# A change to a kernel

A Trainium2 kernel in Tile for eight cores. Each change is traced through the code before it is run; then its result is given, and at the end why.

## The inputs

From the reference program:

~~~python
kernel_name = 'mk_conv_preact_d1_conv_nchw256_8b64b0'
def setup_float32(seed: int = 0):
    np.random.seed(seed)
    _w = jnp.asarray
    def _rec_inputs():
        import jax
        import jax.numpy as jnp
        _gk = jax.random.key(0)
        x = 7.22e-05 + 1 * jax.random.normal(jax.random.fold_in(_gk, 1), (32, 256, 32, 32), jnp.float32)
        return x
    x = _rec_inputs()
    def _L0_conv_setup():
        import jax, jax.numpy as jnp
        import numpy as np
        N_HEADS = 8
        EMBED_C = 256
        OUT_C = 256
        MASK_CENTER = True
        def _to_multihead(t):
            B, C, S = t.shape
            return jnp.transpose(t.reshape(B, N_HEADS, C // N_HEADS, S), (0, 1, 3, 2))
        key = jax.random.key(0)
        ks = jax.random.split(key, 5)
        B, C, H, W = (32, 256, 32, 32)
        x = jax.random.normal(ks[0], (B, C, H, W), dtype=jnp.float32)
        s = 1.0 / np.sqrt(C)
        q_w = jax.random.normal(ks[1], (EMBED_C, C), dtype=jnp.float32) * s
        q_b = jax.random.normal(ks[2], (EMBED_C,), dtype=jnp.float32) * s
        kv_w = jax.random.normal(ks[3], (EMBED_C + OUT_C, C), dtype=jnp.float32) * s
        kv_b = jax.random.normal(ks[4], (EMBED_C + OUT_C,), dtype=jnp.float32) * s
        return {'x': x, 'q_w': q_w, 'q_b': q_b, 'kv_w': kv_w, 'kv_b': kv_b}
    _L0_conv_all = _L0_conv_setup()
    _L0_conv_in = {k: v for k, v in _L0_conv_all.items() if k in ('q_w', 'q_b', 'kv_w', 'kv_b', )}
    del _L0_conv_all
    return {
        "x": x,
        "L0_conv_q_w": _L0_conv_in["q_w"],
        "L0_conv_q_b": _L0_conv_in["q_b"],
        "L0_conv_kv_w": _L0_conv_in["kv_w"],
        "L0_conv_kv_b": _L0_conv_in["kv_b"],
    }
def setup_inputs():
    return {k: jnp.asarray(v).astype(jnp.bfloat16) for k, v in setup_float32(0).items()}
~~~

## The kernel

This version passes the check below.

~~~python
import concourse.bass as bass
import concourse.tile as tile
from concourse import mybir
BF = mybir.dt.bfloat16
F32 = mybir.dt.float32
ALU = mybir.AluOpType
ACTF = mybir.ActivationFunctionType
def input_shard_spec():
    return {"x": (("core_a", "core_b", "hbm"), None, None, None)}
def kernel(tc, ins, outs):
    nc = tc.nc
    x = ins["x"]
    out = outs[0]
    NI = x.shape[0]
    S = 1024
    CH = 256
    NC = S // CH
    xv = x[:, :, :, :].rearrange("b (t p) h w -> b p t (h w)", p=128)
    ov = out[:, :, :, :].rearrange("(r b) (t p) h w -> b t p r (h w)", b=NI, p=128)
    scale = 1.0 / float(32.0) ** 0.5
    from contextlib import ExitStack
    with ExitStack() as es:
        cpool = es.enter_context(tc.sbuf_pool(name="const", bufs=1))
        rpool = es.enter_context(tc.sbuf_pool(name="recv", bufs=1))
        xpool = es.enter_context(tc.sbuf_pool(name="x", bufs=1))
        qkv = es.enter_context(tc.sbuf_pool(name="qkv", bufs=2))
        ppool = es.enter_context(tc.sbuf_pool(name="p", bufs=7))
        wk = es.enter_context(tc.sbuf_pool(name="wk", bufs=2))
        sps = es.enter_context(tc.psum_pool(name="sps", bufs=3))
        ops = es.enter_context(tc.psum_pool(name="ops", bufs=2))
        recv = [[rpool.tile([128, 8, S], BF, name=f"rv{b}_{t}") for t in range(2)] for b in range(NI)]
        cc = es.enter_context(
            tc.collective(
                replica_groups=[list(range(8))],
                shared_outs=[recv[b][t][:] for b in range(NI) for t in range(2)],
                sems=2 * NI - 1 + NC,
            )
        )
        xt = []
        for b in range(NI):
            xt.append(xpool.tile([128, 2, S], BF, name=f"x{b}"))
        nc.sync.dma_start(out=xt[0][:, 0, :], in_=xv[0][:, 0, :])
        nc.scalar.dma_start(out=xt[0][:, 1, :], in_=xv[0][:, 1, :])
        wq = ppool.tile([128, 2, 256], BF, name="wq", tag="pt")
        nc.sync.dma_start(out=wq[:], in_=ins["L0_conv_q_w"][:, :].rearrange("(t p) c -> p t c", p=128))
        wkv = ppool.tile([128, 4, 256], BF, name="wkv", tag="pt")
        nc.sync.dma_start(out=wkv[:], in_=ins["L0_conv_kv_w"][:, :].rearrange("(t p) c -> p t c", p=128))
        bqk = cpool.tile([128, 4], BF, name="bqk")
        nc.sync.dma_start(out=bqk[:, 0:2], in_=ins["L0_conv_q_b"][:].rearrange("(t p) -> p t", p=128))
        nc.sync.dma_start(out=bqk[:, 2:4], in_=ins["L0_conv_kv_b"][0:256].rearrange("(t p) -> p t", p=128))
        bv1 = cpool.tile([1, 256], BF, name="bv1")
        nc.sync.dma_start(out=bv1[:], in_=ins["L0_conv_kv_b"][256:512].rearrange("(o c) -> o c", o=1))
        for b in range(1, NI):
            nc.sync.dma_start(out=xt[b][:], in_=xv[b])
        ones = cpool.tile([128, 128], BF, name="ones")
        nc.vector.memset(ones[:], 1.0)
        ident = cpool.tile([128, 128], BF, name="ident")
        nc.gpsimd.affine_select(out=ident[:], in_=ones[:, :128], pattern=[[-1, 128]], compare_op=ALU.is_equal,
                                fill=0.0, base=0, channel_multiplier=1)
        gtmp = cpool.tile([128, 128], F32, name="gtmp")
        nc.vector.memset(gtmp[:], 0.125)
        gmat = cpool.tile([128, 128], F32, name="gmat")
        nc.gpsimd.affine_select(out=gmat[:], in_=gtmp[:], pattern=[[-8, 16], [0, 8]], compare_op=ALU.is_ge,
                                fill=0.0, base=0, channel_multiplier=1)
        nc.gpsimd.affine_select(out=gmat[:], in_=gmat[:], pattern=[[8, 16], [0, 8]], compare_op=ALU.is_ge,
                                fill=0.0, base=7, channel_multiplier=-1)
        dsel = cpool.tile([128, NC, 32], BF, name="dsel")
        nc.vector.memset(dsel[:], 0.0)
        for c in range(NC):
            nc.vector.memset(dsel[:, c, c : c + 1], 1.0)
        rsel = cpool.tile([128, NC, 4, 32], BF, name="rsel")
        for c in range(NC):
            nc.gpsimd.affine_select(out=rsel[:, c], in_=ones[:, :128].rearrange("p (a b) -> p a b", a=4),
                                    pattern=[[-32, 4], [0, 32]], compare_op=ALU.is_equal,
                                    fill=0.0, base=-c, channel_multiplier=1)
        dinit = cpool.tile([128, CH], F32, name="dinit")
        nc.vector.memset(dinit[:], 1.0)
        for c in range(NC):
            lo = 1 if c == 0 else 0
            nc.gpsimd.affine_select(out=dinit[:, lo:],
                                    in_=dinit[:, lo:], pattern=[[0, CH - lo]], compare_op=ALU.not_equal,
                                    fill=0.0, base=-c, channel_multiplier=1)
            for h in range(1, 4):
                nc.gpsimd.affine_select(out=dinit[:, lo:], in_=dinit[:, lo:], pattern=[[0, CH - lo]],
                                        compare_op=ALU.not_equal, fill=0.0, base=-(c + 32 * h), channel_multiplier=1)
        neghalf = cpool.tile([128, 2], F32, name="neghalf")
        nc.vector.memset(neghalf[:], -0.5)
        wT = cpool.tile([128, 2, 768], BF, name="wT")
        for ct in range(2):
            tp = sps.tile([128, 768], BF, name="tp", tag="S")
            for o in range(6):
                src = wq[:, o, ct * 128 : ct * 128 + 128] if o < 2 else wkv[:, o - 2, ct * 128 : ct * 128 + 128]
                nc.tensor.transpose(tp[:, o * 128 : o * 128 + 128], src, ident[:])
            nc.vector.tensor_copy(wT[:, ct, :], tp[:])
        bvb = cpool.tile([128, 2, 256], BF, name="bvb")
        bp = sps.tile([128, 256], F32, name="bp", tag="S")
        nc.tensor.matmul(bp[:], lhsT=ones[0:1, 0:128], rhs=bv1[:], start=True, stop=True)
        for j in range(2):
            nc.vector.tensor_copy(bvb[:, j, :], bp[:])
        dones = cpool.tile([128, 32], BF, name="dones")
        nc.vector.memset(dones[:], 1.0)
        st_img = {}
        def norm_parts(b):
            D = {"done": set()}
            st_img[b] = D
            def alloc():
                D["stats"] = wk.tile([128, 2, 2, 6], F32, name="stats")
                D["mv"] = wk.tile([128, 2, 2], F32, name="mv")
                D["q"] = [qkv.tile([128, S], BF, name=f"q{t}") for t in range(2)]
                D["k"] = [qkv.tile([128, S], BF, name=f"k{t}") for t in range(2)]
                D["v"] = qkv.tile([128, 8, 256], BF, name="v")
            def st(t, k):
                def f():
                    if t == 0 and k == 0:
                        alloc()
                    nc.vector.bn_stats(D["stats"][:, t, k, :], xt[b][:, t, k * 512 : k * 512 + 512])
                    if k == 1:
                        nc.vector.bn_aggr(D["mv"][:, t, :], D["stats"][:, t, :, :])
                return f
            def chain_a():
                mv = D["mv"]
                sq = wk.tile([128, 2], F32, name="sq")
                nc.vector.tensor_tensor(sq[:], mv[:, :, 0], mv[:, :, 0], ALU.mult)
                nc.vector.scalar_tensor_tensor(mv[:, :, 1], mv[:, :, 1], 1e-5, sq[:], ALU.add, ALU.add)
            def chain_b():
                mv = D["mv"]
                gp = aux()
                nc.tensor.matmul(gp[:, 0:4], lhsT=gmat[:], rhs=mv[:].rearrange("p a b -> p (a b)"), start=True, stop=True)
                gs = wk.tile([128, 2, 2], F32, name="gs")
                D["gs"] = gs
                nc.vector.tensor_copy(gs[:].rearrange("p a b -> p (a b)"), gp[:, 0:4])
                sq2 = wk.tile([128, 2], F32, name="sq2")
                nc.vector.tensor_tensor(sq2[:], gs[:, :, 0], gs[:, :, 0], ALU.mult)
                var = wk.tile([128, 2], F32, name="var")
                nc.vector.tensor_tensor(var[:], gs[:, :, 1], sq2[:], ALU.subtract)
                nc.vector.tensor_scalar(var[:], var[:], 1e-5, None, ALU.max)
                rstd = wk.tile([128, 2], F32, name="rstd")
                D["rstd"] = rstd
                nc.gpsimd.tensor_tensor(rstd[:], var[:], neghalf[:], ALU.pow)
            def xn(n):
                def f():
                    if n == 0:
                        D["nmr"] = wk.tile([128, 2], F32, name="nmr")
                        nc.vector.scalar_tensor_tensor(D["nmr"][:], D["gs"][:, :, 0], -1.0, D["rstd"][:], ALU.mult, ALU.mult)
                        D["xn"] = qkv.tile([128, 2, S], BF, name="xn", bufs=1)
                    sl = slice(n * 512, n * 512 + 512)
                    for t in range(2):
                        nc.vector.tensor_scalar(D["xn"][:, t, sl], xt[b][:, t, sl], D["rstd"][:, t : t + 1],
                                                D["nmr"][:, t : t + 1], ALU.mult, ALU.add)
                return f
            return [st(0, 0), st(0, 1), st(1, 0), st(1, 1), chain_a, chain_b, xn(0), xn(1)]
        def aux():
            return ops.tile([128, 512], F32, name="aux", tag="od")
        def qk(b, which, t, n, eng="v"):
            def f():
                D = st_img[b]
                D["done"].add(("qk"[which], t, n))
                dst = D["q" if which == 0 else "k"][t]
                pp = aux()
                o = which * 256 + t * 128
                sl = slice(n * 512, n * 512 + 512)
                for ct in range(2):
                    nc.tensor.matmul(pp[:], lhsT=wT[:, ct, o : o + 128], rhs=D["xn"][:, ct, sl],
                                     start=(ct == 0), stop=(ct == 1))
                bias = bqk[:, which * 2 + t : which * 2 + t + 1]
                if eng == "v":
                    nc.vector.tensor_scalar(dst[:, sl], pp[:], bias, None, ALU.add)
                else:
                    nc.scalar.activation(dst[:, sl], pp[:], ACTF.Identity, bias=bias)
            return f
        def vv(b, m):
            def f():
                D = st_img[b]
                D["done"].add(("v", m))
                pp = aux()
                for n in range(2):
                    kb = 2 * m + n
                    for ct in range(2):
                        nc.tensor.matmul(pp[:, n * 256 : n * 256 + 256], lhsT=D["xn"][:, ct, kb * 128 : kb * 128 + 128],
                                         rhs=wT[:, ct, 512:768], start=(ct == 0), stop=(ct == 1))
                nc.vector.tensor_tensor(D["v"][:, 2 * m : 2 * m + 2, :], pp[:].rearrange("p (a b) -> p a b", a=2),
                                        bvb[:], ALU.add)
            return f
        def emit_S(b, t, c, j):
            D = st_img[b]
            assert {("k", t, (2 * j + 1) // 4), ("q", t, c // 2)} <= D["done"], (b, t, c, j, D["done"])
            Q, K = D["q"][t], D["k"][t]
            diag = j == c
            w = 384 if diag else 512
            pts = []
            for g in range(2):
                sp = sps.tile([128, 2, 512], F32, name="sp", tag="S")
                for i in range(2):
                    for u in range(2):
                        h = 2 * g + u
                        kb = 2 * j + i
                        r = slice(32 * h, 32 * h + 32)
                        lo, off = (256, 128) if diag and i == 1 else (i * 256, 0)
                        nc.tensor.matmul(sp[:, u, lo : lo + CH - off], lhsT=K[r, kb * 128 : kb * 128 + 128],
                                         rhs=Q[r, c * CH + off : c * CH + CH], start=True, stop=True)
                pt = ppool.tile([128, 2, 512], BF, name="pt")
                nc.scalar.activation(pt[:, :, :w], sp[:, :, :w], ACTF.Exp, scale=scale)
                if diag:
                    v = pt[:].rearrange("p u (i f) -> p u i f", i=2)[:, :, :, :128]
                    nc.gpsimd.affine_select(out=v, in_=v, pattern=[[0, 2], [0, 2], [1, 128]], compare_op=ALU.is_ge,
                                            fill=0.0, base=-1, channel_multiplier=-1)
                pts.append(pt)
            return pts
        cur = {}
        vq, pq, oq = [], [], []
        def emit_PV(slot, pts, now):
            b, t, c, j, first, last, direct = slot
            D = st_img[b]
            assert ("v", j) in D["done"], (b, t, c, j)
            V = D["v"]
            if first:
                cur["od"] = ops.tile([128, 2, CH], F32, name="od", tag="od")
            od = cur["od"]
            diag = j == c
            for kind in range(2):
                for i in range(2):
                    for h in range(4):
                        r = slice(32 * h, 32 * h + 32)
                        if kind == 0:
                            lhsT = V[:, 2 * j + i, 128 * t + 32 * h : 128 * t + 32 * h + 32]
                        else:
                            lhsT = dones[:] if direct else dsel[:, c, :]
                        lo, off = (256, 128) if diag and i == 1 else (i * 256, 0)
                        nc.tensor.matmul(od[r, kind, off:], lhsT=lhsT, rhs=pts[h // 2][:, h % 2, lo : lo + CH - off],
                                         start=(first and kind == 0 and i == 0), stop=(last and kind == 1 and i == 1),
                                         skip_group_check=True, tile_position=(0, 32 * h))
            if not last:
                return
            if direct:
                sl = slice(c * CH, c * CH + CH)
                rd = wk.tile([128, CH], F32, name="rd", tag="rec")
                if c == 0:
                    nc.vector.tensor_scalar(od[:, 1, 0:1], od[:, 1, 0:1], 1.0, None, ALU.add)
                nc.vector.reciprocal(rd[:], od[:, 1, :])
                at = wk.tile([128, CH], BF, name="atd", tag="recb")
                nc.vector.tensor_tensor(at[:], od[:, 0, :], rd[:], ALU.mult)
                ot = wk.tile([128, CH], BF, name="otd", tag="dsb")
                nc.vector.tensor_tensor(ot[:], at[:], xt[b][:, t, sl], ALU.add)
                sem = cc.sems[2 * b + t + c]
                dst = recv[b][t][:, :, sl]
                inc = cc.remote_dma_broadcast_einops(dst, ot[:], remote_sem=sem, repeat="R p f -> S p R f")
                cc.wait_inc(sem, inc, acquire=[dst])
                nc.sync.dma_start(out=ov[b, t][:, :, sl], in_=dst)
                return
            if c == 0:
                D["o", t] = wk.tile([128, NC, CH], BF, name="osb")
                D["d", t] = wk.tile([128, CH], F32, name="dsb")
            osb, dsb = D["o", t], D["d", t]
            nc.vector.tensor_copy(osb[:, c, :], od[:, 0, :])
            nc.vector.tensor_tensor(dsb[:], od[:, 1, :], dinit[:] if c == 0 else dsb[:], ALU.add)
            if c == NC - 1:
                G = {}
                def rcp(n):
                    def f():
                        if n == 0:
                            G["rec"] = wk.tile([128, CH], F32, name="rec")
                            G["recb"] = wk.tile([128, CH], BF, name="recb")
                        sl = slice(n * 128, n * 128 + 128)
                        nc.vector.reciprocal(G["rec"][:, sl], dsb[:, sl])
                        nc.vector.tensor_copy(G["recb"][:, sl], G["rec"][:, sl])
                    return f
                def rpb(n):
                    def f():
                        rp = aux()
                        for i in range(2):
                            nc.tensor.matmul(rp[:, i * 256 : i * 256 + 256],
                                             lhsT=rsel[:, 2 * n + i].rearrange("p a b -> p (a b)"),
                                             rhs=G["recb"][:], start=True, stop=True)
                        o2 = osb[:, 2 * n : 2 * n + 2, :].rearrange("p c f -> p (c f)")
                        nc.vector.tensor_tensor(o2, o2, rp[:], ALU.mult)
                        sl = slice(n * 512, n * 512 + 512)
                        nc.gpsimd.tensor_tensor(o2, o2, xt[b][:, t, sl], ALU.add)
                    return f
                def send():
                    sem = cc.sems[2 * b + t]
                    inc = cc.remote_dma_broadcast_einops(recv[b][t][:], osb[:].rearrange("p c f -> p (c f)"), remote_sem=sem,
                                                         repeat="R p f -> S p R f")
                    cc.wait_inc(sem, inc, acquire=[recv[b][t][:]])
                    nc.sync.dma_start(out=ov[b, t], in_=recv[b][t][:])
                vq[0:0] = [(now + 1, rcp(0), 1.0), (now + 1, rcp(1), 1.0)]
                pq[0:0] = [(now + 4, rpb(0), 0.6), (now + 5, rpb(1), 0.6)]
                oq.append((now + 7, send))
        E = mybir.EngineType
        es.enter_context(tc.manual_schedule(engines={E.PE, E.DVE, E.Activation, E.Pool}))
        slots = []
        for b in range(NI):
            for t in range(2):
                direct = b == NI - 1 and t == 1
                for c in range(NC - 1, -1, -1) if direct else range(NC):
                    order = [c] + list(range(c))
                    for n, j in enumerate(order):
                        slots.append((b, t, c, j, n == 0, n == len(order) - 1, direct))
        parts = norm_parts(0)
        for f in parts[:7]:
            f()
        qk(0, 1, 0, 0)()
        qk(0, 0, 0, 0, "a")()
        extra = {0: [parts[7], vv(0, 0)], 1: [qk(0, 1, 0, 1)], 2: [qk(0, 0, 0, 1), vv(0, 1)], 3: [vv(0, 2)]}
        pq.append((4, vv(0, 3), 0.6))
        pq.extend([(5, qk(0, 1 - i % 2, 1, i // 2), 0.66) for i in range(4)])
        def plan(b, at):
            p = norm_parts(b)
            units = [qk(b, 1, 0, 0), qk(b, 0, 0, 0), vv(b, 0), qk(b, 1, 0, 1), qk(b, 0, 0, 1), vv(b, 1), vv(b, 2),
                     vv(b, 3), qk(b, 1, 1, 0), qk(b, 0, 1, 0), qk(b, 1, 1, 1), qk(b, 0, 1, 1)]
            def after_a():
                p[4]()
                pq.insert(0, (clock[0] + 2, after_b, 0.4))
            def after_b():
                p[5]()
                vq.insert(0, (clock[0] + 1, p[6], 0.5))
                vq.insert(1, (clock[0] + 1, last_xn, 0.5))
            def last_xn():
                p[7]()
                pq.extend([(clock[0] + 1, f, 0.65) for f in units])
            vq.extend([(at + i, f, 0.7) for i, f in enumerate(p[:4])])
            vq.append((at + 4, after_a, 0.2))
        LAG = 2
        pend = []
        load, clock = [0.0], [0]
        def pump(n, used):
            clock[0] = n
            load[0] = max(0.0, load[0] + used - 1.8)
            def take(q):
                for e in q:
                    if e[0] <= n:
                        q.remove(e)
                        e[1]()
                        load[0] += e[2] if len(e) > 2 else 0.0
                        return True
                return False
            if load[0] < 1.5:
                take(pq)
            while load[0] < 0.9 and take(vq):
                pass
            while take(oq):
                pass
        n = 0
        for slot in slots + [None] * LAG:
            if slot is not None:
                if n % 20 == (4 if n < 20 else 1) and n // 20 + 1 < NI:
                    plan(n // 20 + 1, n)
                b, t, c, j = slot[:4]
                pend.append((slot, emit_S(b, t, c, j)))
            used = 0.0
            if len(pend) > LAG or slot is None:
                sl = pend.pop(0)
                emit_PV(*sl, n)
                used = 0.67 if sl[0][5] else 0.0
            for f in extra.get(n, []):
                f()
            pump(n, used)
            n += 1
        while pq or vq or oq:
            pump(n, 0.0)
            n += 1
~~~

## The check

Each version is built for the chip and then run in the instruction-level simulator with its race detector on. The run must end, and the outputs must be finite and agree with the reference within bounds. A version can fail by a data race, a semaphore race, a deadlock, NaN or inf, wrong values, a read of memory that it has not written, or a refusal by the build. The simulator fills memory that was never written with NaN and refuses most reads of bytes that still belong to an earlier tile. Tile gives a tile its slot at its first write; tiles of one tag take their slots in the order in which the code first writes them, while other ready work may be reordered; a deadlock over slots is found when the kernel is built. The race detector takes semaphore waits and drains, with what follows from them, as order. Queue order serves between TensorE's matmuls and transposes, except in the row-tile case below; on another engine it does not order a compute instruction's write after an earlier compute instruction's read, whatever the distance. It also counts as data races, when nothing orders them, two engines on one PSUM bank and 32-partition quadrant, reads included; two matmuls from different row tiles of one tiling mode into one bank and quadrant; and two Pool instructions in which different Q7 cores both read or both write the same 16 partitions, the cores being counted from each operand's start partition. A wait on an engine's compute instruction covers its earlier compute instructions. Most reads of SBUF or PSUM bytes last written under another tensor's name are refused, padding included.

## Change 1, to the kernel above

~~~diff
--- before.py
+++ after.py
@@ -33,7 +33,7 @@
             tc.collective(
                 replica_groups=[list(range(8))],
                 shared_outs=[recv[b][t][:] for b in range(NI) for t in range(2)],
-                sems=2 * NI - 1 + NC,
+                sems=2 * NI - 2 + 2 * NC,
             )
         )
         xt = []
@@ -241,7 +241,7 @@
                 nc.vector.tensor_tensor(at[:], od[:, 0, :], rd[:], ALU.mult)
                 ot = wk.tile([128, CH], BF, name="otd", tag="dsb")
                 nc.vector.tensor_tensor(ot[:], at[:], xt[b][:, t, sl], ALU.add)
-                sem = cc.sems[2 * b + t + c]
+                sem = cc.sems[2 * b + NC * t + c]
                 dst = recv[b][t][:, :, sl]
                 inc = cc.remote_dma_broadcast_einops(dst, ot[:], remote_sem=sem, repeat="R p f -> S p R f")
                 cc.wait_inc(sem, inc, acquire=[dst])
@@ -263,6 +263,8 @@
                         sl = slice(n * 128, n * 128 + 128)
                         nc.vector.reciprocal(G["rec"][:, sl], dsb[:, sl])
                         nc.vector.tensor_copy(G["recb"][:, sl], G["rec"][:, sl])
+                        if n == 1:
+                            pq[0:0] = [(clock[0] + 2, rpb(0), 0.6), (clock[0] + 2, rpb(1), 0.6)]
                     return f
                 def rpb(n):
                     def f():
@@ -275,6 +277,8 @@
                         nc.vector.tensor_tensor(o2, o2, rp[:], ALU.mult)
                         sl = slice(n * 512, n * 512 + 512)
                         nc.gpsimd.tensor_tensor(o2, o2, xt[b][:, t, sl], ALU.add)
+                        if n == 1:
+                            oq.append((clock[0] + 1, send))
                     return f
                 def send():
                     sem = cc.sems[2 * b + t]
@@ -282,16 +286,14 @@
                                                          repeat="R p f -> S p R f")
                     cc.wait_inc(sem, inc, acquire=[recv[b][t][:]])
                     nc.sync.dma_start(out=ov[b, t], in_=recv[b][t][:])
-                vq[0:0] = [(now + 1, rcp(0), 1.0), (now + 1, rcp(1), 1.0)]
-                pq[0:0] = [(now + 4, rpb(0), 0.6), (now + 5, rpb(1), 0.6)]
-                oq.append((now + 7, send))
+                vq[0:0] = [(now, rcp(0), 1.0), (now, rcp(1), 1.0)]
         E = mybir.EngineType
         es.enter_context(tc.manual_schedule(engines={E.PE, E.DVE, E.Activation, E.Pool}))
         slots = []
         for b in range(NI):
             for t in range(2):
-                direct = b == NI - 1 and t == 1
-                for c in range(NC - 1, -1, -1) if direct else range(NC):
+                direct = b == NI - 1
+                for c in range(NC):
                     order = [c] + list(range(c))
                     for n, j in enumerate(order):
                         slots.append((b, t, c, j, n == 0, n == len(order) - 1, direct))
@@ -350,7 +352,7 @@
             if len(pend) > LAG or slot is None:
                 sl = pend.pop(0)
                 emit_PV(*sl, n)
-                used = 0.67 if sl[0][5] else 0.0
+                used = (2.3 if sl[0][6] else 0.67) if sl[0][5] else 0.0
             for f in extra.get(n, []):
                 f()
             pump(n, used)
~~~

### Trace

1. The diff, hunk by hunk.
 - `sems=` goes from `2 * NI - 1 + NC` to `2 * NI - 2 + 2 * NC`.
 - The direct path's semaphore index becomes `2 * b + NC * t + c`.
 - `rcp(1)` itself queues both `rpb` units at `clock[0] + 2`.
 - `rpb(1)` itself queues `send`.
 - The old fixed-time queueing goes; the `rcp` units become due at `now`.
 - `direct` now covers both `t` of the last image, with `c` ascending.
 - `used` is 2.3 at a direct last slot. Tags touched: `rec`, `recb`, `dsb`, `osb`, `od`.

2. Semaphores. The batch of 32 over eight cores gives NI = 4, so `sems` is 8 - 2 + 8 = 14. Non-direct images b = 0..2 use `2 * b + t`, which is 0..5. Direct b = 3 uses 6 + 4t + c: 6..9 for t = 0 and 10..13 for t = 1. Every index is used once and the largest is 13. With the old formula t = 0 and t = 1 would have overlapped; the new one separates them. No wait can be met by another transfer's increment.

3. Numbers in the direct path for t = 0. `lhsT = dones[:]` is 128x32 of ones, so all 32 rows of a head in `od[:, 1, :]` hold the denominator. The strict mask leaves query 0 without keys; `if c == 0` adds 1.0 to `od[:, 1, 0:1]`, so the reciprocal is finite and the attention term is 0. The residual slice `xt[b][:, t, sl]` matches the 256 columns. The group's first matmuls carry start at kind 0, i 0; later columns find clear bits and overwrite, as the Trainium skill's PSUM page states. The four heads sit in four quadrants. On the diagonal the first matmul of each kind covers all 256 columns. Ascending c starts with c = 0, where one slot is both first and last; the `stop` and `start` expressions handle that.

4. Does the chained queueing keep the order of writes and reads? `rcp(0)` stands before `rcp(1)` in `vq`, and other insertions at the front cannot swap the two. `rpb` is created only after `rcp(1)` has written the second half of `recb`, and `send` only after `rpb(1)`. `take` returns directly after calling a unit, so insertion during iteration does no harm. The closing `while pq or vq or oq` loop drains the rest. Every value is written before its reader is emitted.

5. Do the asserts survive the new load? Image b occupies slots 20b to 20b+19. Plan 3 is made at n = 41. A hand run from a nearly empty load gives statistics at about 45 to 48, `after_a` near 49, `after_b` at 51 and `last_xn` near 52. Units 1 and 2 come at about 53 and 54, two `rpb` at 55 and 56, then units 3 to 7 at 57 to 61. Slot 60 needs units 1 and 2, slot 63 needs units 4 and 5, and PV at n = 62 needs unit 3: all present.

6. The direct phase slows `pump`. At n = 61 unit 7 and `rcp(0)` bring the load to 1.65. At 62, 2.3 - 1.8 raises it to 2.15: nothing is taken. At 63 it is 0.35, and unit 8 makes 1.0. At 64 it is about 1.5. At 65 unit 9 and `rcp(1)` run, at 66 unit 10, then two `rpb` at 67 and 68, units 11 and 12 near 69 and 70. Slot 70 needs units 9 and 10; slot 73 needs 11 and 12. `vv(3, 3)`, unit 8, is needed only from PV of slot 66 at n = 68. The asserts hold with several slots spare.

7. Can slots deadlock? At n = 64 the direct tail of (3,0,1) writes new `rd`, `atd` and `otd` on DVE while `rcp(1)` of (2,1) is still unemitted. Live with later uses: one `rec`, one `recb`, one `dsb`, all from group (2,1). Each tag has two slots. The other slot holds the tile of (3,0,0): `rd` and `atd` had their last reads on DVE at n = 62, and `otd` is held only until its broadcast has left.

8. If slots rotated strictly, `atd` of (3,0,1) would wait for `recb`, whose `rpb` matmuls need an `od` slot that the same DVE instruction frees, which would be a cycle. The library describes slots as allocated from a pool of free ones, chosen at first write. The slot of (3,0,0) is free then, so the new tile takes it and no later instruction is waited for. The same covers (3,0,2) at n = 67 and (3,0,3) at 71. That closes the cycle, although the closing line lies in the allocator and not in the kernel.

9. `od` slots. From n = 63 one slot holds the open `od`; the other serves `aux` tiles, each released by a DVE or Activation read emitted in the same unit. A completed `od` is evacuated in the same `emit_PV`. No allocation finds both slots held by tiles whose reads come later in the code.

10. Earlier images. `rcp` runs a slot earlier than before and `rpb` about the same or earlier. `osb` has two slots and its next-but-one group starts 20 slots later, after `send`. A `dsb` is read out within a few slots of its group's end, before the third `dsb` appears.

11. Transfers. Each direct broadcast writes a 256-column slice of `recv[3][t]`, has its own semaphore, and its output DMA follows `wait_inc` with `acquire=[dst]`. The slices are disjoint. The send of (2,1) now falls among the direct sends in the same order on every core. The lines inside `cc` are left out; no cycle shows in the printed ones. SBUF does not grow: no tag gains a larger tile.

12. Weighing. The riskiest new access is the `atd`/`otd` write at n = 64 in the tags still holding (2,1)'s tiles; the free second slot closes it. Semaphore indices, asserts and values close on printed lines. The forecast is a pass, with a slot deadlock as the main remaining risk.

Verdict before the run: it passes the check (chance of passing: 73 in 100).

### Result

The version passed the check.

## Why change 1 passed

A near version read memory that it had not written, or went out of bounds:

~~~text
concourse.bass_interp.WorkerFailure: Worker process crashed during simulation: 1 (exit code 1), 2 (exit code 1), 3 (exit code 1), 4 (exit code 1), 5 (exit code 1), 6 (exit code 1), 7 (exit code 1), 8 (exit code 1)
Worker 1 raised RuntimeError: Attempt to read data for sbuf tensor recb_2611 (id: 236) accessed memory that's potentially conflicting with
- recb_1839 (line 262, id: 174)
(The other workers' errors are in this exception's `raised`, and on stderr.)
~~~

From that version to this one:

~~~diff
--- before.py
+++ after.py
@@ -264,4 +264,6 @@
                         nc.vector.reciprocal(G["rec"][:, sl], dsb[:, sl])
                         nc.vector.tensor_copy(G["recb"][:, sl], G["rec"][:, sl])
+                        if n == 1:
+                            pq[0:0] = [(clock[0] + 2, rpb(0), 0.6), (clock[0] + 2, rpb(1), 0.6)]
                     return f
                 def rpb(n):
@@ -276,4 +278,6 @@
                         sl = slice(n * 512, n * 512 + 512)
                         nc.gpsimd.tensor_tensor(o2, o2, xt[b][:, t, sl], ALU.add)
+                        if n == 1:
+                            oq.append((clock[0] + 1, send))
                     return f
                 def send():
@@ -284,6 +288,4 @@
                     nc.sync.dma_start(out=ov[b, t], in_=recv[b][t][:])
                 vq[0:0] = [(now, rcp(0), 1.0), (now, rcp(1), 1.0)]
-                pq[0:0] = [(now + 3, rpb(0), 0.6), (now + 4, rpb(1), 0.6)]
-                oq.append((now + 5, send))
         E = mybir.EngineType
         es.enter_context(tc.manual_schedule(engines={E.PE, E.DVE, E.Activation, E.Pool}))
~~~

The easiest break is `recb` of group (2,1). `rcp(1)` waits in `vq` until `load[0] < 0.9`, while `rpb` in `pq` needs only `load[0] < 1.5` and is tried first. The new cost of 2.3 at direct slots delays `rcp(1)`. Run by hand, `rcp(0)` comes at n = 61, nothing at 62, and `rcp(1)` at 65 (66 if rounding puts the 1.5 at n = 64 just under the limit).

Here `if n == 1:` inside `rcp` queues both `rpb` units, so the matmul reading `G["recb"][:]` is emitted only after both halves are written. `send` follows `rpb(1)` in the same way.

The near version queued `rpb(0)` for `now + 3`, which is 64. At 65 at the latest it was taken from `pq` before `vq` was tried, with the second half of `recb` unwritten. The message agrees: the read of `recb_2611` met bytes of `recb_1839`, an earlier tile of the tag. It does not name the groups; (2,1) is likely.

The deciding rule, that such a read is refused, comes from the check and the message. The passing kernel used fixed times too, due at `now + 1` and `now + 4`, but with 0.67 at every last slot, four of them in each `(b, t)`, and with (3,1) as the only direct `(b, t)`.

On a chip. No chip run of this version is shown, and a pass in the simulator leaves that open.

The trace in hindsight. Step 4 decided it: `rpb` exists only after `rcp(1)`, and `send` only after `rpb(1)`. The load run in steps 5 and 6 recounts correctly up to n = 64; there rounding puts the 1.5 just under the limit, so unit 9 is taken at 64, unit 10 at 65, unit 11 and `rcp(1)` at 66, and the `rpb` units at 68 and 69.

Step 10 is false where it says "`rpb` about the same or earlier": for (2,1) they run at 68 and 69, while the old due times from now = 61 were 65 and 66. Its "`rcp` runs a slot earlier than before" fails there too: `rcp(1)` of (2,1) comes at 66, against 63 in a hand run of the old kernel. The later times are harmless.

Step 8 rested on the allocator and step 11 on the left-out `cc` lines. The pass settles the slot deadlock doubt of steps 7 to 9 and the order of the transfers for the check.

To carry over. When a change alters the load or delay of a scheduler that emits work from several queues, check whether a consumer queued by a fixed time can be emitted before its producer. Having the producer queue the consumer holds the order at any load.
